# A change to a kernel

A Trainium2 kernel in Tile for eight cores. Each change is traced through the code before it is run; then its result is given, and at the end why.

## The inputs

From the reference program:

~~~python
kernel_name = 'mk_sandwich_d1_jaxref_r4_f5bb2b'
~~~

The reference program's inputs, by name, type and shape, before any split over the cores:

~~~text
L0_attn_x: bfloat16 [8, 512, 256]
L0_attn_Wqk_t: bfloat16 [256, 256]
L0_attn_Wv_t: bfloat16 [256, 256]
L0_attn_Wo_t: bfloat16 [256, 256]
L0_attn_tau_t: bfloat16 [16, 1, 1]
L0_attn_Wqk_c: bfloat16 [256, 256]
L0_attn_Wv_c: bfloat16 [256, 256]
L0_attn_Wo_c: bfloat16 [256, 256]
L0_attn_tau_c: bfloat16 [8, 1, 1]
L0_attn_ln1_w: bfloat16 [256]
L0_attn_ln1_b: bfloat16 [256]
L0_attn_ln2_w: bfloat16 [256]
L0_attn_ln2_b: bfloat16 [256]
L0_attn_gamma1: bfloat16 [256]
L0_attn_gamma2: bfloat16 [256]
L0_ffn_w_router: bfloat16 [256, 8]
L0_ffn_w1: bfloat16 [8, 256, 1024]
L0_ffn_b1: bfloat16 [8, 1024]
L0_ffn_w2: bfloat16 [8, 1024, 256]
L0_ffn_b2: bfloat16 [8, 256]
~~~

## The kernel

This version passes the check below. Parts that the changes do not touch are left out, as marked.

~~~python
import concourse.bass as bass
from concourse import mybir
from concourse.libnrt import TRN2_NUM_CORES_PER_NODE as NODE
from concourse.libnrt import PhysicalAddress, get_dma_mask_from_physical, logical_to_physical_core_id
BF = mybir.dt.bfloat16
F = mybir.dt.float32
U32 = mybir.dt.uint32
I16 = mybir.dt.int16
I32 = mybir.dt.int32
ET = mybir.EngineType
A = mybir.AluOpType
AF = mybir.ActivationFunctionType
X = mybir.AxisListType.X
# ... lines 14 to 18 left out
def mask(src, dst, node):
    return get_dma_mask_from_physical(phys(src, node), phys(dst, node))
def input_shard_spec():
    return {"L0_attn_x": (("core_a", "core_b", "hbm"), None, None)}
def kernel(tc, ins, outs):
    nc = tc.nc
    def behind(inst, prev):
        tc.add_manual_dep(inst.ins, prev.ins.name, mybir.DependencyInfo(mybir.DependencyClass.NoSync, mybir.DependencyReason.DATA))
    with tc.tile_pool(name="cp", bufs=1) as cp, tc.tile_pool(name="sp", bufs=2) as sp:
        ap_cm = tc.tile_pool(name="ap", bufs=2)
        wp = ap_cm.__enter__()
        pp_cm = tc.tile_pool(name="pp", bufs=1, space=bass.MemoryType.PSUM)
        pp = pp_cm.__enter__()
        n_ps = [0]
# ... lines 33 to 70 stand in the diff
            nc.sync.dma_start(out=w1[:, e, :, :], in_=ins["L0_ffn_w1"][e].rearrange("(k p) h -> p k h", p=128))
            nc.sync.dma_start(out=w2[:, e, :, :], in_=ins["L0_ffn_w2"][e].rearrange("(k p) h -> p k h", p=128))
        ident = cp.tile([128, 128], BF, name="ident")
        epst = cp.tile([128, 1], F, name="epst")
        eps2 = cp.tile([128, 1], F, name="eps2")
        wrm = wp.tile([128, 512], BF, name="wrm", bufs=1)
        qA = wp.tile([128, 4, 16, 32], BF, name="qA", bufs=1)
        qB = wp.tile([128, 4, 16, 32], BF, name="qB", bufs=1)
        V = wp.tile([128, 4, 16, 17], BF, name="V", bufs=1)
        onesF = wp.tile([128, 128], F, name="onesF", bufs=1)
        cmask = wp.tile([128, 128], F, name="cmask", bufs=1)
        iota8 = cp.tile([128, 4, 8], F, name="iota8")
        utri = cp.tile([128, 128], BF, name="utri")
        onesB = cp.tile([128, 128], BF, name="onesB")
        iota1 = cp.tile([128, 512], I16, name="iota1")
        every = cp.tile([128, 8, 4, 256], BF, name="every")
        xg = cp.tile([128, 2, 2, 1024], BF, name="xg")
        yeb = [cp.tile([128, 2, 1024], BF, name=f"ye{i}") for i in range(2)]
        mv0 = cp.tile([128, 4, 2], F, name="mv0")
        r0 = cp.tile([128, 4, 1], F, name="r0")
# ... lines 91 to 130 stand in the diff
                nc.vector.bn_aggr(out=mv0[:, t, :], in_=st[:])
# ... lines 132 to 189 stand in the diff
                nc.vector.tensor_tensor(out=rem[:, :, hs], in0=q2[:, :, hs], in1=col(qA, 16), op=A.subtract)
                nc.vector.tensor_copy(out=col(qA, 17), in_=rem[:, :, hs])
# ... lines 192 to 198 stand in the diff
                                            src[:, t, 4 * g : 4 * g + 4, :].rearrange("p h d -> p (h d)"), ident[:])
                nc.vector.tensor_copy(out=aT[:, g, :], in_=ps[:, 0:512])
                if act:
# ... lines 202 to 314 stand in the diff
        def bn(src, mv, t):
            st = sp.tile([128, 6], F, name="st", tag="st", bufs=4)
            nc.vector.bn_stats(out=st[:], in_=src)
            nc.vector.bn_aggr(out=mv[:, t, :], in_=st[:])
        def rs(h, r, var, scale=1.0):
            hs = slice(2 * h, 2 * h + 2)
            nc.scalar.activation(r[:, hs, :], var[:, hs, :], AF.Ln, bias=epst[:], scale=scale)
            nc.scalar.activation(r[:, hs, :], r[:, hs, :], AF.Exp, scale=-0.5)
# ... lines 323 to 336 stand in the diff
        vT = wp.tile([128, 2, 512], BF, name="vT", bufs=1)
        L = wp.tile([128, 2, 128], F, name="L", bufs=1)
        nmx = cp.tile([128, 2], F, name="nmx")
        Pc = wp.tile([128, 2, 128], BF, name="Pc", bufs=1)
        den = cp.tile([128, 2], F, name="den")
# ... lines 342 to 355 left out
        v4 = cp.tile([128, 4, 1], F, name="v4")
        pr = cp.tile([128, 4, 8], F, name="pr")
        ps_ = cp.tile([128, 4, 1], F, name="ps_")
        gw = cp.tile([128, 4, 2], F, name="gw")
        cnti = cp.tile([1, 32], I32, name="cnti")
# ... lines 361 to 368 stand in the diff
        shp = {}
        def shapes(key, eng, et):
            vals = regs(8, [et], 1, 512)
# ... lines 372 to 388 stand in the diff
                nc.tensor.matmul(Yv(t, 264), lhsT=attT[:, 1, tsl(t)], rhs=wo_t[:, 1, :], start=False, stop=True, skip_group_check=True)
            warm(6)
            bn(Yv(0), mv2, 0)
            bn(Yv(1), mv2, 1)
            rs(0, r2, mv2[:, :, 1:2])
            bn(Yv(2), mv2, 2)
            neg(0, nm2, mv2[:, :, 0:1], r2)
            bn(Yv(3), mv2, 3)
            tpp = [sm(BF), sm(BF)]
            def norm2(t):
                if t % 2 == 0:
                    nc.vector.tensor_scalar(out=xh[:, t, :], in0=Yv(t), scalar1=mv2[:, t, 0:1], scalar2=r2[:, t, :],
                                            op0=A.subtract, op1=A.mult)
                else:
                    nc.scalar.activation(xh[:, t, :], Yv(t), AF.Identity, scale=r2[:, t, :], bias=nm2[:, t, :])
                for k in range(2):
# ... lines 405 to 414 stand in the diff
                    for k in range(2):
                        nc.tensor.matmul(qps[:, i * 256 : i * 256 + 256], lhsT=lcT[:, k, tsl(2 * h + i)], rhs=wqk_c[:, k, :],
                                         start=k == 0, stop=k == 1)
                nc.vector.tensor_copy(out=qc[:, 2 * h, :], in_=qps[:, 0:256])
                nc.scalar.copy(out=qc[:, 2 * h + 1, :], in_=qps[:, 256:512])
# ... lines 420 to 432 left out
            for t in range(4):
                for m in range(2):
                    nc.tensor.matmul(gps[:, tsl(m)], lhsT=qc[:, t, tsl(m)], rhs=qc[:, t, tsl(m)], start=t == 0 and m == 0, stop=t == 3,
                                     skip_group_check=True)
            nc.vector.scalar_tensor_tensor(out=GI[:], in0=gps.rearrange("p (m c) -> p m c", m=2), scalar=-0.5,
                                           in1=ident[:].unsqueeze(1).to_broadcast([128, 2, 128]), op0=A.mult, op1=A.mult)
            vps = [sm(), sm()]
            for m in range(2):
                for k in range(2):
                    nc.tensor.matmul(vps[m][:], lhsT=wv_c[:, k, tsl(m)], rhs=lcT[:, k, :], start=k == 0, stop=k == 1)
                nc.scalar.copy(out=vT[:, m, :], in_=vps[m][:])
                if m == 0:
                    nc.tensor.matmul(gps, lhsT=onesF[:], rhs=GI[:].rearrange("p m c -> p (m c)"), start=False, stop=True,
                                     skip_group_check=True)
            warm(6)
            for m in range(2):
                nc.vector.scalar_tensor_tensor(out=L[:, m, :], in0=gps[:, tsl(m)], scalar=tauc[:, m : m + 1], in1=cmask[:],
                                               op0=A.mult, op1=A.add)
                nc.vector.tensor_reduce(out=nmx[:, m : m + 1], in_=L[:, m, :], axis=X, op=A.max, negate=True)
                nc.scalar.activation(Pc[:, m, :], L[:, m, :], AF.Exp, bias=nmx[:, m : m + 1], accum_out=den[:, m : m + 1])
            for m in range(2):
                nc.vector.reciprocal(out=den[:, m : m + 1], in_=den[:, m : m + 1])
                nc.vector.tensor_scalar(out=Pc[:, m, :], in0=Pc[:, m, :], scalar1=den[:, m : m + 1], scalar2=None, op0=A.mult)
                ps = sm()
                nc.tensor.matmul(ps[:, 0:264], lhsT=Pc[:, m, :], rhs=wo_c[:, m, :], start=True, stop=True)
                if m == 0:
                    nc.scalar.copy(out=PW[:, m, :], in_=ps[:, 0:264])
                else:
                    nc.vector.tensor_copy(out=PW[:, m, 0:128], in_=ps[:, 0:128])
                    nc.scalar.copy(out=PW[:, m, 128:264], in_=ps[:, 128:264])
# ... lines 463 to 474 left out
            def half4(h):
                hs = slice(2 * h, 2 * h + 2)
                neg(h, nm3, mv3[:, :, 0:1], r3)
                nc.vector.tensor_tensor(out=nmc[:, hs, :], in0=nm3[:, hs, :], in1=mv0[:, hs, 0:1], op=A.subtract)
            def nm4_(h):
                hs = slice(2 * h, 2 * h + 2)
# ... lines 481 to 496 left out
            for h in range(2):
                hs = slice(2 * h, 2 * h + 2)
# ... lines 499 to 512 left out
            ib = mif[:].unsqueeze(3).to_broadcast([128, 4, 2, 8])
# ... lines 514 to 521 left out
            for i in range(4):
                nc.tensor.matmul(pv, lhsT=onesB[:], rhs=sq[:, i, 1, :].unsqueeze(1).to_broadcast([128, 4, 16]), start=False, stop=i == 3,
                                 skip_group_check=True)
# ... lines 525 to 564 left out
        wp = ap_cm.__enter__()
        pp_cm = tc.tile_pool(name="fp", bufs=1, space=bass.MemoryType.PSUM, reuse_waits="tile")
        fp = pp_cm.__enter__()
        def ft(tag, bufs, dt=F):
            n_ps[0] += 1
            return fp.tile([128, 512 if dt == F else 1024], dt, name=f"f{n_ps[0]}", tag=tag, bufs=bufs)
        with tc.manual_schedule(engines=ALL):
            xes = {}
            def takeA(e):
                xes[e] = wp.tile([128, 2, 1024], BF, name="xe", tag="xe", bufs=3)
                nc.vector.tensor_copy(out=xes[e][:, :, 0:512], in_=xg[:, :, 0, bass.ds(sA[e], 512)])
            def takeB(e):
                nc.vector.tensor_copy(out=xes[e][:, :, bass.ds(cA[e], 512)], in_=xg[:, :, 1, bass.ds(sB[e], 512)])
# ... lines 578 to 581 left out
            for j in range(2):
# ... lines 583 to 585 left out
                if j == 0:
                    nc.scalar.copy(out=xg[:, 1, 0, 0:512], in_=gx[1][:])
                    nc.vector.tensor_copy(out=xg[:, 0, 0, 0:512], in_=gx[0][:])
                    takeA(0)
                else:
                    for k in range(2):
                        nc.scalar.copy(out=xg[:, k, 1, 256:512], in_=gx[2 + k][:, 256:512])
                        nc.vector.tensor_copy(out=xg[:, k, 1, 0:256], in_=gx[2 + k][:, 0:256])
            ptp = [ft("y", 2, BF), ft("y", 2, BF), ft("t", 2, BF), ft("t", 2, BF)]
            for q in range(4):
                for b in range(2):
                    for i in range(4):
                        sb = 2 * q + b
                        nc.tensor.transpose(ptp[q][:, b * 512 + i * 128 : b * 512 + i * 128 + 128],
                                            P[:, sb // 4, i, sb % 4 * 128 : sb % 4 * 128 + 128], ident[:])
# ... lines 601 to 605 left out
        def ffn1(e, m):
# ... lines 607 to 609 left out
            ps = ft("h", 4)
            for k in range(2):
                nc.tensor.matmul(ps[:].shape_from_register(pe), lhsT=w1[:, e, k, m * 128 : m * 128 + 128],
                                 rhs=xes[e][:, k, 0:512].shape_from_register(pe), start=k == 0, stop=k == 1)
            return nc.scalar.activation(hTs[e][:, m, :].shape_from_register(ac), ps[:].shape_from_register(ac), AF.Gelu_apprx_tanh,
                                        bias=vec[:, e * 8 + m : e * 8 + m + 1])
        def ffn2(e, k, ms):
            if 0 in ms:
                ypss[e, k] = ft("y", 2)
            yps, pe, dv = ypss[e, k], shp["pe"][e], shp["dve"][e]
            for m in ms:
                nc.tensor.matmul(yps[:].shape_from_register(pe), lhsT=w2[:, e, m, k * 128 : k * 128 + 128],
# ... lines 622 to 628 stand in the diff
        def pt(q):
            nc.vector.tensor_copy(out=PT[:, 2 * q : 2 * q + 2, :].rearrange("p s n -> p (s n)"), in_=ptp[q][:])
        wsl = wp.tile([128, NSB], F, name="wsl", bufs=1)
        ysb = wp.tile([128, NSB, 256], BF, name="ysb", bufs=1)
# ... lines 633 to 635 left out
        with tc.manual_schedule(engines=ALL):
            nc.scalar.copy(out=PT[:, 0:2, :].rearrange("p s n -> p (s n)"), in_=ptp[0][:])
            nc.scalar.copy(out=PT[:, 2:4, :].rearrange("p s n -> p (s n)"), in_=ptp[1][:])
            takeB(0)
            nc.vector.reduce_sum(out=ps_[:], in_=pr[:], axis=X)
            nc.vector.reciprocal(out=ps_[:], in_=ps_[:])
            pt(2)
            nc.vector.tensor_tensor(out=gw[:], in0=pr[:, :, 0:2], in1=ps_[:].to_broadcast([128, 4, 2]), op=A.mult)
            nc.vector.tensor_copy(out=gh[:, :, :, 0], in_=gw[:])
            nc.vector.tensor_tensor(out=gh[:, :, :, 1], in0=gw[:], in1=gh[:, :, :, 0], op=A.subtract)
            take(1)
            pt(3)
            for t in range(4):
                nc.gpsimd.tensor_scalar(out=x1[:, t, :], in0=x1[:, t, :], scalar1=nm3[:, t, :], scalar2=None, op0=A.add)
# ... lines 650 to 652 left out
            for sb in range(NSB):
                for i in range(4):
                    nc.tensor.matmul(wps[:, sb * 2 : sb * 2 + 2], lhsT=P[:, sb // 4, i, sb % 4 * 128 : sb % 4 * 128 + 128],
                                     rhs=gh[:, i, sb // 4, :], start=i == 0, stop=i == 3)
            nc.vector.reduce_sum(out=wsl[:], in_=wps[:, 0 : 2 * NSB].rearrange("p (s a) -> p s a", a=2), axis=X)
# ... lines 658 to 670 left out
            for k in range(2):
                for sb in range(NSB):
                    o = sb % 2 * 256 + k * 128
                    nc.tensor.transpose(tps[sb // 2][:, o : o + 128], yS[:, k, sb // 4, sb % 4 * 128 : sb % 4 * 128 + 128], ident[:])
            for sb in range(NSB):
                src, w_ = tps[sb // 2][:, sb % 2 * 256 : sb % 2 * 256 + 256], wsl[:, sb : sb + 1]
                if sb // 2 % 2 == 0:
                    nc.vector.tensor_scalar(out=ysb[:, sb, :], in0=src, scalar1=w_, scalar2=None, op0=A.mult)
# ... lines 679 to 714 left out
        with tc.collective(replica_groups=[list(range(8))], shared_outs=[every[:]], sems=4) as cc:
            cc.wait_entry_barrier(synchronizes=[every[:]])
            for arm in tc.SwitchCoreId([ET.Pool, ET.SP], n=2 * NODE):
                core, node = arm.logical % 8, arm.node_id_4
                base = arm.logical - core
                dst = PhysicalAddress.from_phys(phys(base, node))
                for t in range(4):
                    if core > 0:
                        cc.remote_dma(every[:, core, t, :], mine[:, t, :], remote_sem=cc.sems[t], pid=dst.pnc, routing_id=dst.rid,
# ... lines 724 to 727 left out
                    cc.wait_inc(cc.sems[t], sum(mask(base + c, base, node).bit_count() for c in range(1, 8)), acquire=[every[:, 1:8, t]])
# ... lines 729 to 731 left out
~~~

## The check

Each version is built for the chip and then run in the instruction-level simulator with its race detector on. The run must end, and the outputs must be finite and agree with the reference within bounds. A version can fail by a data race, a semaphore race, a deadlock, NaN or inf, wrong values, a read of memory that it has not written, or a refusal by the build. The simulator fills memory that was never written with NaN and refuses most reads of bytes that still belong to an earlier tile. Tile gives a tile its slot at its first write; tiles of one tag take their slots in the order in which the code first writes them, while other ready work may be reordered; a deadlock over slots is found when the kernel is built.

## Change 1, to the kernel above

~~~diff
--- before.py
+++ after.py
@@ -33,38 +33,47 @@
         def big(dt=F):
             n_ps[0] += 1
             return pp.tile([128, 1024 if dt == F else 2048], dt, name=f"big{n_ps[0]}", tag="big", bufs=3)
+        def one(tag, dt=F):
+            n_ps[0] += 1
+            return pp.tile([128, 512 if dt == F else 1024], dt, name=f"{tag}{n_ps[0]}", tag=tag, bufs=1)
         def sm(dt=F):
-            n_ps[0] += 1
-            return pp.tile([128, 512 if dt == F else 1024], dt, name=f"sm{n_ps[0]}", tag="sm", bufs=2)
+            return one("sa" if n_ps[0] % 2 else "sb", dt)
         x = cp.tile([128, 4, 256], BF, name="x")
-        nc.sync.dma_start(out=x[:], in_=ins["L0_attn_x"][0].rearrange("(p t) d -> p t d", t=4))
-        rows = cp.tile([88, 128], BF, name="rows")
+        xv = ins["L0_attn_x"][0].rearrange("(p t) d -> p t d", t=4)
+        nc.sync.dma_start(out=x[:, 0:2, :], in_=xv[:, 0:2, :])
+        nc.scalar.dma_start(out=x[:, 2:4, :], in_=xv[:, 2:4, :])
+        rows1 = cp.tile([4, 128], BF, name="rows1")
+        rows = cp.tile([84, 128], BF, name="rows")
         tau_b = cp.tile([128, 16], BF, name="tau_b")
         def loadw(name, dst):
             nc.sync.dma_start(out=dst, in_=ins[name].rearrange("(k p) e -> p k e", p=128))
+        def loadrow(dst, name):
+            nc.sync.dma_start(out=dst, in_=ins[name].rearrange("(k p) -> k p", p=128))
         wt = wp.tile([128, 2, 512], BF, name="wt", bufs=1)
+        nc.sync.dma_start(out=tau_b[:], in_=ins["L0_attn_tau_t"].rearrange("h a b -> (a b h)").partition_broadcast(128))
         loadw("L0_attn_Wqk_t", wt[:, :, 0:256])
-        nc.scalar.dma_start(out=tau_b[:], in_=ins["L0_attn_tau_t"].rearrange("h a b -> (a b h)").partition_broadcast(128))
-        for i, n in enumerate(["L0_attn_ln1_w", "L0_attn_ln1_b", "L0_attn_ln2_w", "L0_attn_ln2_b"]):
-            (nc.scalar if i < 2 else nc.sync).dma_start(out=rows[64 + 2 * i : 66 + 2 * i, :], in_=ins[n].rearrange("(k p) -> k p", p=128))
-        nc.scalar.dma_start(out=rows[0:64, :], in_=ins["L0_ffn_b1"].rearrange("e (m p) -> (e m) p", p=128))
-        nc.sync.dma_start(out=rows[72:88, :], in_=ins["L0_ffn_b2"].rearrange("e (k p) -> (e k) p", p=128))
+        loadrow(rows1[0:2, :], "L0_attn_ln1_w")
+        loadrow(rows1[2:4, :], "L0_attn_ln1_b")
         loadw("L0_attn_Wv_t", wt[:, :, 256:512])
+        wr = cp.tile([128, 2, 8], BF, name="wr")
+        loadw("L0_ffn_w_router", wr[:])
+        gam = wp.tile([128, 2, 256], BF, name="gam", bufs=1)
+        nc.sync.dma_start(out=gam[:, 0, :], in_=ins["L0_attn_gamma1"][:].partition_broadcast(128))
         wo_t = wp.tile([128, 2, 264], BF, name="wo_t", bufs=1)
         loadw("L0_attn_Wo_t", wo_t[:, :, 0:256])
-        gam = wp.tile([128, 2, 256], BF, name="gam", bufs=1)
-        nc.sync.dma_start(out=gam[:, 0, :], in_=ins["L0_attn_gamma1"][:].partition_broadcast(128))
         nc.sync.dma_start(out=gam[:, 1, :], in_=ins["L0_attn_gamma2"][:].partition_broadcast(128))
+        wo_c = wp.tile([128, 2, 264], BF, name="wo_c", bufs=1)
+        loadw("L0_attn_Wo_c", wo_c[:, :, 0:256])
+        tauc_b = cp.tile([128, 8], BF, name="tauc_b")
+        nc.sync.dma_start(out=tauc_b[:], in_=ins["L0_attn_tau_c"].rearrange("h a b -> (a b h)").partition_broadcast(128))
+        loadrow(rows[64:66, :], "L0_attn_ln2_w")
+        loadrow(rows[66:68, :], "L0_attn_ln2_b")
+        nc.sync.dma_start(out=rows[0:64, :], in_=ins["L0_ffn_b1"].rearrange("e (m p) -> (e m) p", p=128))
+        nc.sync.dma_start(out=rows[68:84, :], in_=ins["L0_ffn_b2"].rearrange("e (k p) -> (e k) p", p=128))
         wqk_c = wp.tile([128, 2, 256], BF, name="wqk_c", bufs=1)
         loadw("L0_attn_Wqk_c", wqk_c[:])
         wv_c = wp.tile([128, 2, 256], BF, name="wv_c", bufs=1)
         loadw("L0_attn_Wv_c", wv_c[:])
-        wo_c = wp.tile([128, 2, 264], BF, name="wo_c", bufs=1)
-        loadw("L0_attn_Wo_c", wo_c[:, :, 0:256])
-        tauc_b = cp.tile([128, 8], BF, name="tauc_b")
-        nc.sync.dma_start(out=tauc_b[:], in_=ins["L0_attn_tau_c"].rearrange("h a b -> (a b h)").partition_broadcast(128))
-        wr = cp.tile([128, 2, 8], BF, name="wr")
-        loadw("L0_ffn_w_router", wr[:])
         w1 = cp.tile([128, 8, 2, 1024], BF, name="w1")
         w2 = cp.tile([128, 8, 8, 256], BF, name="w2")
         for e in range(8):
@@ -91,40 +100,49 @@
         r1 = cp.tile([128, 4, 1], F, name="r1")
         nm1 = cp.tile([128, 4, 1], F, name="nm1")
         st16 = cp.tile([128, 16], F, name="st16")
-        vec = cp.tile([128, 88], F, name="vec")
+        vec1 = cp.tile([128, 4], F, name="vec1")
+        vec = cp.tile([128, 84], F, name="vec")
         xh = wp.tile([128, 4, 256], BF, name="xh", bufs=1)
+        xT = wp.tile([128, 2, 512], BF, name="xT", bufs=1)
         lnT = wp.tile([128, 2, 512], BF, name="lnT", bufs=1)
         sq_ = wp.tile([128, 4, 16, 16], F, name="sq_", bufs=1)
         q2 = cp.tile([128, 4, 16], F, name="q2")
         rem = cp.tile([128, 4, 16], F, name="rem")
         aT = wp.tile([128, 4, 512], BF, name="aT", bufs=1)
         bT = wp.tile([128, 4, 512], BF, name="bT", bufs=1)
-        def ln_transpose(src, iw, ib, name):
-            lnT = wp.tile([128, 2, 512], BF, name=name, bufs=1)
-            for k in range(2):
-                ps = sm(BF)
-                for t in range(4):
-                    nc.tensor.transpose(ps[:, t * 128 : t * 128 + 128], src[:, t, k * 128 : k * 128 + 128], ident[:])
-                nc.vector.tensor_copy(out=lnT[:, k, :], in_=ps[:, 0:512])
-            return lnT
+        y0h = wp.tile([128, 4, 256], BF, name="y0h", bufs=1)
+        y0l = wp.tile([128, 4, 256], BF, name="y0l", bufs=1)
+        Xc = cp.tile([128, 4, 8], F, name="Xc")
+        XR = cp.tile([128, 4, 8], F, name="XR")
+        csb = cp.tile([128, 8], F, name="csb")
+        tauc = cp.tile([128, 2], F, name="tauc")
+        att = wp.tile([128, 4, 256], BF, name="att", bufs=1)
+        attT = wp.tile([128, 2, 512], BF, name="attT", bufs=1)
+        Yb = []
+        def Yv(t, n=256):
+            return Yb[t // 2][:, (t % 2) * 512 : (t % 2) * 512 + n]
+        def tsl(t):
+            return slice(t * 128, t * 128 + 128)
         with tc.manual_schedule(engines={ET.PE, ET.DVE, ET.Activation, ET.Pool}):
             nc.scalar.preload_act_table_set("natural_log_exp_and_others")
             nc.vector.memset(wrm[:], 0.0)
             nc.gpsimd.memset(ident[:], 1.0)
+            nc.gpsimd.affine_select(out=ident[:], in_=ident[:], compare_op=A.is_equal, fill=0.0, base=0,
+                                    pattern=[[-1, 128]], channel_multiplier=1)
             nc.gpsimd.memset(epst[:], EPS)
             nc.gpsimd.memset(eps2[:], EPS * EPS)
-            nc.gpsimd.affine_select(out=ident[:], in_=ident[:], compare_op=A.is_equal, fill=0.0, base=0,
-                                    pattern=[[-1, 128]], channel_multiplier=1)
             nc.vector.memset(qA[:, :, :, 16:32], 0.0)
             nc.vector.memset(qA[:, :, :, 19:22], -0.5)
-            nc.vector.memset(qB[:, :, :, 16:32], 0.0)
-            nc.vector.memset(qB[:, :, :, 16:19], -0.5)
             nc.vector.memset(V[:, :, :, 16:17], 1.0)
-            scr = big()
+            nc.gpsimd.memset(qB[:, :, :, 16:32], 0.0)
+            nc.gpsimd.memset(qB[:, :, :, 16:19], -0.5)
+            scr = one("sa")
             def warm0(n, cols=512):
                 for _ in range(n):
                     nc.tensor.matmul(scr[:, 0:cols], lhsT=wrm[:, 0:128], rhs=wrm[:, 0:cols], start=True, stop=True)
-            warm0(12)
+            warm0(5)
+            xl = big(BF)
+            xps, lps = xl[:, 0:1024], xl[:, 1024:2048]
             for t in range(4):
                 st = sp.tile([128, 6], F, name="st", tag="st", bufs=4)
                 nc.vector.bn_stats(out=st[:], in_=x[:, t, :])
@@ -132,58 +150,57 @@
                 if t == 1:
                     nc.vector.tensor_scalar(out=st16[:], in0=tau_b[:], scalar1=-0.25, scalar2=1e-30, op0=A.mult, op1=A.max)
                     nc.vector.scalar_tensor_tensor(out=st16[:], in0=tau_b[:], scalar=0.25, in1=st16[:], op0=A.mult, op1=A.max)
-            nc.scalar.activation(st16[:], st16[:], AF.Ln)
-            nc.scalar.activation(st16[:], st16[:], AF.Exp, scale=0.5)
+                    nc.scalar.activation(st16[:], st16[:], AF.Ln)
+                    nc.scalar.activation(st16[:], st16[:], AF.Exp, scale=0.5)
+                for k in range(2):
+                    nc.tensor.transpose(xps[:, k * 512 + t * 128 : k * 512 + t * 128 + 128], x[:, t, k * 128 : k * 128 + 128], ident[:])
+            for k in range(2):
+                nc.scalar.copy(out=xT[:, k, :], in_=xps[:, k * 512 : k * 512 + 512])
             nc.scalar.activation(r1[:], mv0[:, :, 1:2], AF.Ln, bias=eps2[:], scale=1.0 + EPS)
             nc.scalar.activation(r1[:], r1[:], AF.Exp, scale=-0.5)
             nc.vector.scalar_tensor_tensor(out=nm1[:], in0=mv0[:, :, 0:1], scalar=-1.0, in1=r1[:], op0=A.mult, op1=A.mult)
-            vps = sm(BF)
-            nc.tensor.transpose(vps[:, 0:88], rows[:], ident[0:88, 0:88])
+            warm0(2)
+            vps = one("sb", BF)
+            nc.tensor.transpose(vps[:, 0:4], rows1[:], ident[0:4, 0:4])
+            warm0(2)
             for k in range(2):
                 wv_ = wt[:, k, 0:256].rearrange("p (h d) -> p h d", d=16)
                 nc.gpsimd.tensor_tensor(out=wv_, in0=wv_, in1=st16[:].unsqueeze(2).to_broadcast([128, 16, 16]), op=A.mult)
-            lps = [sm(BF), big(BF)]
-            for h in range(2):
-                for t in (2 * h, 2 * h + 1):
-                    if t % 2 == 0:
-                        nc.vector.tensor_scalar(out=xh[:, t, :], in0=x[:, t, :], scalar1=r1[:, t, :], scalar2=nm1[:, t, :],
-                                                op0=A.mult, op1=A.add)
-                    else:
-                        nc.scalar.activation(xh[:, t, :], x[:, t, :], AF.Identity, scale=r1[:, t, :], bias=nm1[:, t, :])
-                if h == 0:
-                    nc.vector.tensor_copy(out=vec[:], in_=vps[:, 0:88])
+            for t in range(4):
+                if t % 2 == 0:
+                    nc.vector.tensor_scalar(out=xh[:, t, :], in0=x[:, t, :], scalar1=r1[:, t, :], scalar2=nm1[:, t, :],
+                                            op0=A.mult, op1=A.add)
+                else:
+                    nc.scalar.activation(xh[:, t, :], x[:, t, :], AF.Identity, scale=r1[:, t, :], bias=nm1[:, t, :])
+            nc.vector.tensor_copy(out=vec1[:], in_=vps[:, 0:4])
             for h in range(2):
                 for t in (2 * h, 2 * h + 1):
                     for k in range(2):
-                        o = k * 256 + t % 2 * 128
-                        nc.tensor.transpose(lps[h][:, o : o + 128], xh[:, t, k * 128 : k * 128 + 128], ident[:])
+                        o = h * 512 + k * 256 + t % 2 * 128
+                        nc.tensor.transpose(lps[:, o : o + 128], xh[:, t, k * 128 : k * 128 + 128], ident[:])
                 hs = slice(256 * h, 256 * h + 256)
-                nc.vector.tensor_scalar(out=lnT[:, 0, hs], in0=lps[h][:, 0:256], scalar1=vec[:, 64:65], scalar2=vec[:, 66:67],
-                                        op0=A.mult, op1=A.add)
-                nc.scalar.activation(lnT[:, 1, hs], lps[h][:, 256:512], AF.Identity, scale=vec[:, 65:66], bias=vec[:, 67:68])
+                nc.vector.tensor_scalar(out=lnT[:, 0, hs], in0=lps[:, h * 512 : h * 512 + 256], scalar1=vec1[:, 0:1],
+                                        scalar2=vec1[:, 2:3], op0=A.mult, op1=A.add)
+                nc.scalar.activation(lnT[:, 1, hs], lps[:, h * 512 + 256 : h * 512 + 512], AF.Identity, scale=vec1[:, 1:2],
+                                     bias=vec1[:, 3:4])
             nc.scalar.activation(r0[:], mv0[:, :, 1:2], AF.Ln, bias=epst[:])
             nc.scalar.activation(r0[:], r0[:], AF.Exp, scale=-0.5)
+            warm0(1)
+            vp = big()
             pj = big()
             def proj(ps, w, n):
                 for t in range(4):
                     for k in range(2):
                         nc.tensor.matmul(ps[:, t * n : t * n + n], lhsT=lnT[:, k, t * 128 : t * 128 + 128], rhs=w[:, k, :],
                                          start=k == 0, stop=k == 1)
-            def qnat(c, h, eng):
-                src = pj[:, c * 512 + 256 * h : c * 512 + 256 * h + 256].rearrange("p (t h d) -> p t h d", t=2, d=16)
-                ts, hs = slice(2 * h, 2 * h + 2), slice(8 * c, 8 * c + 8)
-                if c == 0:
-                    nc.scalar.copy(out=qA[:, ts, hs, 0:16], in_=src)
-                    nc.scalar.activation(sq_[:, ts, hs, :], qA[:, ts, hs, 0:16], AF.Square)
-                else:
-                    nc.vector.tensor_copy(out=qA[:, ts, hs, 0:16], in_=src)
-                    nc.gpsimd.tensor_tensor(out=sq_[:, ts, hs, :], in0=qA[:, ts, hs, 0:16], in1=qA[:, ts, hs, 0:16], op=A.mult)
-                nc.vector.tensor_copy(out=qB[:, ts, hs, 0:16], in_=src)
-            def qsum(c, h):
-                ts, hs = slice(2 * h, 2 * h + 2), slice(8 * c, 8 * c + 8)
-                nc.vector.reduce_sum(out=q2[:, ts, hs], in_=sq_[:, ts, hs, :], axis=X)
-            def qsplit(c):
-                hs = slice(8 * c, 8 * c + 8)
+            def pq(g):
+                return pj[:, 256 * g : 256 * g + 256].rearrange("p (t h d) -> p t h d", t=4, d=16)
+            def hsl(g):
+                return slice(4 * g, 4 * g + 4)
+            def qsum(g):
+                nc.vector.reduce_sum(out=q2[:, :, hsl(g)], in_=sq_[:, :, hsl(g), :], axis=X)
+            def qsplit(g, n=1):
+                hs = slice(4 * g, 4 * g + 4 * n)
                 def col(q, i):
                     return q[:, :, hs, i : i + 1].rearrange("p t h o -> p t (h o)")
                 nc.vector.tensor_copy(out=col(qA, 16), in_=q2[:, :, hs])
@@ -192,7 +209,7 @@
                 nc.vector.tensor_tensor(out=col(qA, 18), in0=rem[:, :, hs], in1=col(qA, 17), op=A.subtract)
                 nc.vector.tensor_copy(out=qB[:, :, hs, 19:22], in_=qA[:, :, hs, 16:19])
             def abT(g, act):
-                ps = sm(BF)
+                ps = one("sb", BF)
                 for j, src in enumerate((qA, qB)):
                     for t in range(4):
                         nc.tensor.transpose(ps[:, j * 512 + t * 128 : j * 512 + t * 128 + 128],
@@ -202,113 +219,220 @@
                     nc.scalar.copy(out=bT[:, g, :], in_=ps[:, 512:1024])
                 else:
                     nc.vector.tensor_copy(out=bT[:, g, :], in_=ps[:, 512:1024])
-            proj(pj[:, 0:512], wt[:, :, 0:128], 128)
-            for h in range(2):
-                qnat(0, h, None)
-                qsum(0, h)
-            proj(pj[:, 512:1024], wt[:, :, 128:256], 128)
-            vp = big()
+            proj(pj[:, 0:256], wt[:, :, 0:64], 64)
+            nc.vector.tensor_copy(out=qA[:, :, hsl(0), 0:16], in_=pq(0))
+            nc.scalar.copy(out=qB[:, :, hsl(0), 0:16], in_=pq(0))
+            nc.scalar.activation(sq_[:, :, hsl(0), :], qA[:, :, hsl(0), 0:16], AF.Square)
+            proj(pj[:, 256:512], wt[:, :, 64:128], 64)
             proj(vp, wt[:, :, 256:512], 256)
-            warm0(3)
+            nc.vector.tensor_copy(out=qA[:, :, hsl(1), 0:16], in_=pq(1))
+            qsum(0)
             qsplit(0)
+            for t in range(4):
+                nc.scalar.copy(out=V[:, t, :, 0:16], in_=vp[:, t * 256 : t * 256 + 256].rearrange("p (h d) -> p h d", d=16))
+            for g in (2, 3):
+                proj(pj[:, 256 * g : 256 * g + 256], wt[:, :, 64 * g : 64 * g + 64], 64)
+            warm0(1)
             abT(0, True)
-            abT(1, False)
-            for t in range(4):
-                nc.vector.tensor_copy(out=V[:, t, :, 0:16], in_=vp[:, t * 256 : t * 256 + 256].rearrange("p (h d) -> p h d", d=16))
+            for g in (2, 3):
+                nc.vector.tensor_copy(out=qA[:, :, hsl(g), 0:16], in_=pq(g))
             nc.gpsimd.memset(onesB[:], 1.0)
-            nc.gpsimd.memset(onesF[:], 1.0)
-            nc.gpsimd.memset(cmask[:], -1e30)
-            for hh in range(4):
-                nc.gpsimd.memset(cmask[32 * hh : 32 * hh + 32, 32 * hh : 32 * hh + 32], 0.0)
-            for e in range(8):
-                nc.gpsimd.memset(iota8[:, :, e : e + 1], float(e))
-            nc.gpsimd.memset(utri[:], 1.0)
-            nc.gpsimd.affine_select(out=utri[:], in_=utri[:], compare_op=A.is_gt, fill=0.0, base=0,
-                                    pattern=[[1, 128]], channel_multiplier=-1)
-            nc.gpsimd.iota(iota1[:], pattern=[[1, 512]], base=0, channel_multiplier=0)
-        def second_half():
-            for h in range(2):
-                qnat(1, h, None)
-                qsum(1, h)
-            qsplit(1)
-            abT(2, False)
-            abT(3, False)
+            def sqp(g):
+                nc.gpsimd.tensor_tensor(out=sq_[:, :, hsl(g), :], in0=qA[:, :, hsl(g), 0:16], in1=qA[:, :, hsl(g), 0:16], op=A.mult)
+            sqp(1)
             for k in range(2):
                 nc.gpsimd.tensor_tensor(out=wo_t[:, k, 0:256], in0=wo_t[:, k, 0:256], in1=gam[:, 0, :], op=A.mult)
+            sqp(2)
+            sqp(3)
+            for k in range(2):
                 nc.gpsimd.tensor_tensor(out=wo_c[:, k, 0:256], in0=wo_c[:, k, 0:256], in1=gam[:, 1, :], op=A.mult)
-        y0h = wp.tile([128, 4, 256], BF, name="y0h", bufs=1)
-        y0l = wp.tile([128, 4, 256], BF, name="y0l", bufs=1)
-        Xc = cp.tile([128, 4, 8], F, name="Xc")
-        XR = cp.tile([128, 4, 8], F, name="XR")
-        csb = cp.tile([128, 8], F, name="csb")
-        tauc = cp.tile([128, 2], F, name="tauc")
-        def side():
-            y0 = wp.tile([128, 4, 256], F, name="y0", bufs=1)
-            for t in range(4):
-                nc.vector.tensor_scalar(out=y0[:, t, :], in0=x[:, t, :], scalar1=mv0[:, t, 0:1], scalar2=r0[:, t, :],
-                                        op0=A.subtract, op1=A.mult)
-                nc.gpsimd.tensor_copy(out=y0h[:, t, :], in_=y0[:, t, :])
-                nc.gpsimd.tensor_tensor(out=y0l[:, t, :], in0=y0[:, t, :], in1=y0h[:, t, :], op=A.subtract)
-            nc.gpsimd.memset(xg[:, :, :, 512:1024], 0.0)
-            for i in range(2):
-                nc.gpsimd.memset(yeb[i][:], 0.0)
-            for hh in range(4):
-                nc.vector.tensor_scalar(out=tauc[32 * hh : 32 * hh + 32, :], in0=tauc_b[32 * hh : 32 * hh + 32, hh:8:4],
-                                        scalar1=2.0 * 512.0 ** -0.5, scalar2=None, op0=A.mult)
-            xT = ln_transpose(x, None, None, "xT")
-            ps = sm()
-            for t in range(4):
+            PS, E = {}, {}
+            def S(u):
+                g, n = divmod(u, 5)
+                ps = big()
+                PS[u] = ps
+                def mm(hh, jb, o, c0):
+                    p = 32 * hh
+                    w = 512 - c0
+                    nc.tensor.matmul(ps[:, o : o + w], lhsT=aT[p : p + 32, g, jb * 128 : jb * 128 + 128],
+                                     rhs=bT[p : p + 32, g, c0:512], start=True, stop=True)
+                if n == 0:
+                    for hh in range(4):
+                        mm(hh, 2, 256 * hh, 256)
+                else:
+                    for i in range(2):
+                        hh = 2 * ((n - 1) // 2) + i
+                        if n % 2:
+                            mm(hh, 0, 512 * i, 0)
+                        else:
+                            mm(hh, 1, 512 * i, 128)
+                            mm(hh, 3, 512 * i + 384, 384)
+            def ex(u):
+                E[u] = wp.tile([128, 1024], BF, name="E", tag="E", bufs=10)
+                nc.scalar.activation(E[u][:], PS[u][:], AF.Exp, scale=2.0)
+            def up(g, hh, jb, ib):
+                n = 1 + 2 * (hh // 2)
+                if jb == 2:
+                    return E[5 * g], 256 * hh + 128 * (ib - 2)
+                if jb == 0:
+                    return E[5 * g + n], 512 * (hh % 2) + 128 * ib
+                if jb == 1:
+                    return E[5 * g + n + 1], 512 * (hh % 2) + 128 * (ib - 1)
+                return E[5 * g + n + 1], 512 * (hh % 2) + 384
+            lowb = {}
+            def T(u):
+                g, n = divmod(u, 5)
+                hp = 2 * ((n - 1) // 2)
+                if n == 0:
+                    blocks = [(hh, 2, 3) for hh in range(4)]
+                elif n % 2:
+                    blocks = [(hp + i, 0, b) for i in range(2) for b in (1, 2, 3)]
+                else:
+                    blocks = [(hp + i, 1, b) for i in range(2) for b in (2, 3)]
+                ps = one("sb", BF)
+                Lt = wp.tile([128, 768], BF, name="Lt", tag="Lt", bufs=7)
+                for q, (hh, a, b) in enumerate(blocks):
+                    e, o = up(g, hh, a, b)
+                    nc.tensor.transpose(ps[:, q * 128 : q * 128 + 128], e[:, o : o + 128], ident[:])
+                    lowb[g, hh, b, a] = (Lt, q * 128)
+                w = len(blocks) * 128
+                nc.vector.tensor_copy(out=Lt[:, 0:w], in_=ps[:, 0:w])
+            avt = {}
+            def AV(g, hp):
+                if hp == 0:
+                    avt[g] = one("sa")
+                avv = avt[g][:, 0:272].rearrange("p (t h d) -> p t h d", t=4, h=4)
+                for hh in (2 * hp, 2 * hp + 1):
+                    for ib in range(4):
+                        for jb in range(4):
+                            e, o = up(g, hh, jb, ib) if jb <= ib else lowb[g, hh, jb, ib]
+                            nc.tensor.matmul(avv[:, ib, hh, :], lhsT=e[:, o : o + 128], rhs=V[:, jb, 4 * g + hh, :],
+                                             start=jb == 0, stop=jb == 3)
+                av = avv[:, :, 2 * hp : 2 * hp + 2, :]
+                rc = wp.tile([128, 4, 2, 1], F, name="rc", tag="rc")
+                nc.vector.reciprocal(out=rc[:], in_=av[:, :, :, 16:17])
+                c0 = g * 64 + hp * 32
+                nc.vector.tensor_tensor(out=att[:, :, c0 : c0 + 32].rearrange("p t (h d) -> p t h d", h=2),
+                                        in0=av[:, :, :, 0:16], in1=rc[:].to_broadcast([128, 4, 2, 16]), op=A.mult)
+            def attT_(k):
+                ps = one("sb", BF)
+                for t in range(4):
+                    nc.tensor.transpose(ps[:, tsl(t)], att[:, t, k * 128 : k * 128 + 128], ident[:])
+                if k == 0:
+                    nc.vector.tensor_copy(out=attT[:, 0, :], in_=ps[:, 0:512])
+                else:
+                    nc.vector.tensor_copy(out=attT[:, k, 0:256], in_=ps[:, 0:256])
+                    nc.scalar.copy(out=attT[:, k, 256:512], in_=ps[:, 256:512])
+            def ypre(h):
+                Yb.append(big())
+                for t in (2 * h, 2 * h + 1):
+                    nc.tensor.matmul(Yv(t), lhsT=ident[:], rhs=y0h[:, t, :], start=True, stop=False, skip_group_check=True)
+                    nc.tensor.matmul(Yv(t), lhsT=ident[:], rhs=y0l[:, t, :], start=False, stop=False, skip_group_check=True)
+                    nc.tensor.matmul(Yv(t, 264), lhsT=attT[:, 0, tsl(t)], rhs=wo_t[:, 0, :], start=False, stop=False, skip_group_check=True)
+            def chain(g, n=1):
+                for q in range(g, g + n):
+                    nc.vector.tensor_copy(out=qB[:, :, hsl(q), 0:16], in_=qA[:, :, hsl(q), 0:16])
+                    qsum(q)
+                qsplit(g, n)
+            def residual():
+                y0 = sq_[:].rearrange("p t h d -> p t (h d)")
+                for t in range(4):
+                    nc.vector.tensor_scalar(out=y0[:, t, :], in0=x[:, t, :], scalar1=mv0[:, t, 0:1], scalar2=r0[:, t, :],
+                                            op0=A.subtract, op1=A.mult)
+                    nc.gpsimd.tensor_copy(out=y0h[:, t, :], in_=y0[:, t, :])
+                    nc.gpsimd.tensor_tensor(out=y0l[:, t, :], in0=y0[:, t, :], in1=y0h[:, t, :], op=A.subtract)
+            def router():
+                ps = one("sb")
+                for t in range(4):
+                    for k in range(2):
+                        nc.tensor.matmul(ps[:, t * 8 : t * 8 + 8], lhsT=xT[:, k, t * 128 : t * 128 + 128], rhs=wr[:, k, :],
+                                         start=k == 0, stop=k == 1)
                 for k in range(2):
-                    nc.tensor.matmul(ps[:, t * 8 : t * 8 + 8], lhsT=xT[:, k, t * 128 : t * 128 + 128], rhs=wr[:, k, :],
-                                     start=k == 0, stop=k == 1)
-            for k in range(2):
-                nc.tensor.matmul(ps[:, 32:40], lhsT=onesB[:], rhs=wr[:, k, :], start=k == 0, stop=k == 1)
-            nc.vector.tensor_copy(out=csb[:], in_=ps[:, 32:40])
-            for t in range(4):
-                nc.vector.tensor_scalar(out=XR[:, t, :], in0=csb[:], scalar1=mv0[:, t, 0:1], scalar2=None, op0=A.mult)
-            nc.vector.tensor_tensor(out=Xc[:].rearrange("p t e -> p (t e)"), in0=ps[:, 0:32],
-                                    in1=XR[:].rearrange("p t e -> p (t e)"), op=A.subtract)
-            nc.vector.tensor_tensor(out=XR[:], in0=Xc[:], in1=r0[:].to_broadcast([128, 4, 8]), op=A.mult)
-            for w in (wo_t, wo_c):
+                    nc.tensor.matmul(ps[:, 32:40], lhsT=onesB[:], rhs=wr[:, k, :], start=k == 0, stop=k == 1)
+                nc.vector.tensor_copy(out=csb[:], in_=ps[:, 32:40])
+                for t in range(4):
+                    nc.vector.tensor_scalar(out=XR[:, t, :], in0=csb[:], scalar1=mv0[:, t, 0:1], scalar2=None, op0=A.mult)
+                nc.vector.tensor_tensor(out=Xc[:].rearrange("p t e -> p (t e)"), in0=ps[:, 0:32],
+                                        in1=XR[:].rearrange("p t e -> p (t e)"), op=A.subtract)
+                nc.vector.tensor_tensor(out=XR[:], in0=Xc[:], in1=r0[:].to_broadcast([128, 4, 8]), op=A.mult)
+            def wext(w, n):
                 wT = wp.tile([128, 2, 256], BF, name="wT", tag="wT")
-                ps = sm(BF)
+                ps = one("sb", BF)
                 for k in range(2):
                     for j in range(2):
                         nc.tensor.transpose(ps[:, j * 256 + k * 128 : j * 256 + k * 128 + 128], w[:, k, j * 128 : j * 128 + 128], ident[:])
                 nc.vector.tensor_copy(out=wT[:].rearrange("p j d -> p (j d)"), in_=ps[:, 0:512])
-                ps = sm()
+                return wT
+            def wext2(w, wT):
+                ps = one("sb")
                 for k in range(2):
                     for j in range(2):
                         nc.tensor.matmul(ps[:, k * 8 : k * 8 + 8], lhsT=wT[:, j, k * 128 : k * 128 + 128], rhs=wr[:, j, :],
                                          start=j == 0, stop=j == 1)
                 nc.vector.tensor_copy(out=w[:, :, 256:264], in_=ps[:, 0:16].rearrange("p (k e) -> p k e", e=8))
-        att = wp.tile([128, 4, 256], BF, name="att", bufs=1)
-        for g in range(4):
-            if g == 1:
-                second_half()
-                side()
-            av = sm()
-            avv = av[:, 0:272].rearrange("p (t h d) -> p t h d", t=4, h=4)
-            for hp in range(2):
-                Es = []
-                for jb in range(4):
-                    ps = big()
-                    for i in range(2):
-                        o = 32 * (2 * hp + i)
-                        nc.tensor.matmul(ps[:, i * 512 : i * 512 + 512], lhsT=aT[o : o + 32, g, jb * 128 : jb * 128 + 128],
-                                         rhs=bT[o : o + 32, g, :], start=True, stop=True)
-                    E = wp.tile([128, 2, 512], BF, name="E", tag="E", bufs=10)
-                    nc.scalar.activation(E[:].rearrange("p a n -> p (a n)"), ps[:], AF.Exp, scale=2.0)
-                    Es.append(E)
+            wTs = {}
+            def consts1():
+                for hh in range(4):
+                    nc.vector.tensor_scalar(out=tauc[32 * hh : 32 * hh + 32, :], in0=tauc_b[32 * hh : 32 * hh + 32, hh:8:4],
+                                            scalar1=2.0 * 512.0 ** -0.5, scalar2=None, op0=A.mult)
+                nc.gpsimd.memset(onesF[:], 1.0)
+                nc.gpsimd.memset(cmask[:], -1e30)
+                for hh in range(4):
+                    nc.gpsimd.memset(cmask[32 * hh : 32 * hh + 32, 32 * hh : 32 * hh + 32], 0.0)
+                for e in range(8):
+                    nc.gpsimd.memset(iota8[:, :, e : e + 1], float(e))
+                nc.gpsimd.memset(utri[:], 1.0)
+                nc.gpsimd.affine_select(out=utri[:], in_=utri[:], compare_op=A.is_gt, fill=0.0, base=0,
+                                        pattern=[[1, 128]], channel_multiplier=-1)
+                nc.gpsimd.iota(iota1[:], pattern=[[1, 512]], base=0, channel_multiplier=0)
                 for i in range(2):
-                    for ib in range(4):
-                        for jb in range(4):
-                            nc.tensor.matmul(avv[:, ib, 2 * hp + i, :], lhsT=Es[jb][:, i, ib * 128 : ib * 128 + 128],
-                                             rhs=V[:, jb, 4 * g + 2 * hp + i, :], start=jb == 0, stop=jb == 3)
-            rc = wp.tile([128, 4, 4, 1], F, name="rc", tag="rc")
-            nc.vector.reciprocal(out=rc[:], in_=avv[:, :, :, 16:17])
-            nc.vector.tensor_tensor(out=att[:, :, g * 64 : g * 64 + 64].rearrange("p t (h d) -> p t h d", h=4),
-                                    in0=avv[:, :, :, 0:16], in1=rc[:].to_broadcast([128, 4, 4, 16]), op=A.mult)
+                    nc.gpsimd.memset(yeb[i][:], 0.0)
+                nc.gpsimd.memset(xg[:, :, :, 512:1024], 0.0)
+            def vecs():
+                ps = one("sb", BF)
+                nc.tensor.transpose(ps[:, 0:84], rows[:], ident[0:84, 0:84])
+                nc.vector.tensor_copy(out=vec[:], in_=ps[:, 0:84])
+            side = {
+                1: [lambda: abT(1, False)],
+                3: [lambda: chain(2, 2)],
+                5: [lambda: abT(2, False), residual],
+                7: [lambda: abT(3, False)],
+                9: [router, consts1],
+                11: [lambda: wTs.update(t=wext(wo_t, "t"))],
+                13: [lambda: wext2(wo_t, wTs["t"]), vecs],
+                15: [lambda: wTs.update(c=wext(wo_c, "c")), lambda: attT_(0)],
+                17: [lambda: wext2(wo_c, wTs["c"])],
+            }
+            for u in range(3):
+                S(u)
+            chain(1)
+            ex(0)
+            ex(1)
+            avq = []
+            for u in range(1, 20, 2):
+                for v in (u + 2, u + 3):
+                    if v < 20:
+                        S(v)
+                for v in (u + 1, u + 2):
+                    if v < 20:
+                        ex(v)
+                now, avq = avq, []
+                T(u - 1)
+                for a in now[0:1]:
+                    AV(*a)
+                T(u)
+                for a in now[1:]:
+                    AV(*a)
+                for v in (u - 1, u):
+                    if v % 5 in (2, 4):
+                        avq.append((v // 5, v % 5 // 2 - 1))
+                for f in side.get(u, ()):
+                    f()
+            ypre(0)
+            ypre(1)
+            for a in avq:
+                AV(*a)
+            attT_(1)
         def lntiles(name):
             return (cp.tile([128, 4, 2], F, name="mv" + name), cp.tile([128, 4, 1], F, name="r" + name),
                     cp.tile([128, 4, 1], F, name="nm" + name))
@@ -323,14 +447,10 @@
         def neg(h, nmr, mean, r):
             hs = slice(2 * h, 2 * h + 2)
             nc.vector.scalar_tensor_tensor(out=nmr[:, hs, :], in0=mean[:, hs, :], scalar=-1.0, in1=r[:, hs, :], op0=A.mult, op1=A.mult)
-        Yb = [big(), big()]
-        def Yv(t, n=256):
-            return Yb[t // 2][:, (t % 2) * 512 : (t % 2) * 512 + n]
         gb = big()
         def warm(n, cols=512):
             for _ in range(n):
                 nc.tensor.matmul(gb[:, 512 : 512 + cols], lhsT=ident[:], rhs=wt[:, 0, 0:cols], start=True, stop=True, skip_group_check=True)
-        attT = wp.tile([128, 2, 512], BF, name="attT", bufs=1)
         lcT = wp.tile([128, 2, 512], BF, name="lcT", bufs=1)
         qc = wp.tile([128, 4, 256], BF, name="qc", bufs=1)
         GI = wp.tile([128, 2, 128], F, name="GI", bufs=1)
@@ -361,8 +481,6 @@
         cntf = cp.tile([1, 32], F, name="cntf")
         gg = cp.tile([128, 4, 2], F, name="gg")
         sq = ss[:].rearrange("p t a j e -> p t a (j e)")
-        def tsl(t):
-            return slice(t * 128, t * 128 + 128)
         def regs(lo, engines, mn, mx_):
             return nc.values_load_multi_w_load_instructions(cnti[0:1, lo : lo + 8], engines=engines, min_val=mn, max_val=mx_,
                                                             skip_runtime_bounds_check_because=WHY)[1]
@@ -372,17 +490,6 @@
             shp[key] = [eng.shape_register(e) for e in range(8)]
             for e0 in range(0, 8, 4):
                 eng.move_shape(shp[key][e0 : e0 + 4], [[(1, vals[e])] for e in range(e0, e0 + 4)])
-        for k in range(2):
-            ps = sm(BF)
-            for t in range(4):
-                nc.tensor.transpose(ps[:, tsl(t)], att[:, t, k * 128 : k * 128 + 128], ident[:])
-            nc.vector.tensor_copy(out=attT[:, k, 0:256], in_=ps[:, 0:256])
-            nc.scalar.copy(out=attT[:, k, 256:512], in_=ps[:, 256:512])
-            if k == 0:
-                for t in range(4):
-                    nc.tensor.matmul(Yv(t), lhsT=ident[:], rhs=y0h[:, t, :], start=True, stop=False, skip_group_check=True)
-                    nc.tensor.matmul(Yv(t), lhsT=ident[:], rhs=y0l[:, t, :], start=False, stop=False, skip_group_check=True)
-                    nc.tensor.matmul(Yv(t, 264), lhsT=attT[:, 0, tsl(t)], rhs=wo_t[:, 0, :], start=False, stop=False, skip_group_check=True)
         ALL = {ET.PE, ET.DVE, ET.Activation}
         with tc.manual_schedule(engines=ALL):
             for t in range(4):
@@ -405,10 +512,10 @@
                     o = k * 256 + t % 2 * 128
                     nc.tensor.transpose(tpp[t // 2][:, o : o + 128], xh[:, t, k * 128 : k * 128 + 128], ident[:])
             def evac2(h):
-                nc.vector.tensor_scalar(out=lcT[:, 0, h * 256 : h * 256 + 256], in0=tpp[h][:, 0:256], scalar1=vec[:, 68:69],
-                                        scalar2=vec[:, 70:71], op0=A.mult, op1=A.add)
-                nc.scalar.activation(lcT[:, 1, h * 256 : h * 256 + 256], tpp[h][:, 256:512], AF.Identity, scale=vec[:, 69:70],
-                                     bias=vec[:, 71:72])
+                nc.vector.tensor_scalar(out=lcT[:, 0, h * 256 : h * 256 + 256], in0=tpp[h][:, 0:256], scalar1=vec[:, 64:65],
+                                        scalar2=vec[:, 66:67], op0=A.mult, op1=A.add)
+                nc.scalar.activation(lcT[:, 1, h * 256 : h * 256 + 256], tpp[h][:, 256:512], AF.Identity, scale=vec[:, 65:66],
+                                     bias=vec[:, 67:68])
             def qk2(h):
                 qps = sm()
                 for i in range(2):
@@ -622,7 +729,7 @@
                                  rhs=hTs[e][:, m, :].shape_from_register(pe), start=m == 0, stop=m == 7)
             if 7 in ms:
                 nc.vector.tensor_scalar(out=yeb[e % 2][:, k, 0:512].shape_from_register(dv), in0=yps[:].shape_from_register(dv),
-                                        scalar1=vec[:, 72 + e * 2 + k : 73 + e * 2 + k], scalar2=None, op0=A.add)
+                                        scalar1=vec[:, 68 + e * 2 + k : 69 + e * 2 + k], scalar2=None, op0=A.add)
         def give(e, k0, k1):
             nc.vector.tensor_copy(out=yS[:, k0:k1, 0, bass.ds(sA[e], 512)], in_=yeb[e % 2][:, k0:k1, 0:512])
             nc.vector.tensor_copy(out=yS[:, k0:k1, 1, bass.ds(sB[e], 512)], in_=yeb[e % 2][:, k0:k1, bass.ds(cA[e], 512)])
~~~

### Trace

1. Hunks in order.
 - PSUM helper: `sm` (one tag, 2 bufs) becomes tags `sa` and `sb`, 1 buf each; `big` stays at 3.
 - Loads: x is split over two queues; `rows` becomes `rows1` (4 rows) and `rows` (84 rows); DMA order changes.
 - Prologue: new `xT`, `vec1`; `ln_transpose` goes; `scr` moves to `sa`; `xl` is one big tile holding `xps` and `lps`; some memsets move to Pool.
 - Projection: per group of 4 heads, 64 columns each.
 - Attention: moved into the manual schedule; only upper score blocks are computed (`S`, `ex`), lower ones are transposed (`T`, tag `Lt`, 7 bufs), then `AV`.
 - Side work is spread by dictionary; `Yb`, `attT` and `tsl` move up.
 - Last hunks: column indices into `vec`.

2. PSUM space. `big` is 1024 fp32 = 4 KiB = 2 banks, times 3 = 6 banks; `sa` and `sb` take 2 KiB each. Total is 8 banks, exactly the PSUM. The BF variants (2048 and 1024 elements) have the same bytes. Fits.

3. Do the renumbered vectors agree? `rows` has b1 at 0:64, ln2_w at 64:66, ln2_b at 66:68, b2 at 68:84. `evac2` reads 64, 66, 65, 67; `ffn2` reads `68 + e * 2 + k`, last 83. `rows1` has w at 0:2, b at 2:4; the lnT lines read 0, 2, 1, 3. All written by DMAs to those names and transposed by `vps` and `vecs`. Agrees.

4. Big slots. `xl`, `pj`, `vp` hold three. `xl` is last read by the lnT evacuations, `vp` by the V copies, `pj` by the `pq(2)`, `pq(3)` copies, all ahead of `S(0)`. S(0), S(1), S(2) fill three; ex(0) and ex(1) precede S(3), S(4) on u=1; ex(2), ex(3) precede S(5), S(6) on u=3. On u=17, S(19) follows ex(16). `ypre` takes two tiles after ex(19), and `gb` the third. No instruction waits on a later one.

5. Single-buffer tags. `scr` holds `sa` until the last `warm0(1)`, ahead of AV(0,0) at u=5. AV runs (0,0) at 5, (0,1) at 7, (1,0) at 9, (1,1) at 11, (2,0) at 15, (2,1) at 17, (3,0) at 19, (3,1) after the loop. Each `avt[g]` ends before the next starts. In the first schedule every `sb` tile but `vps` is written and read inside one helper, and `vps` is read before `abT(0)`. Consecutive `sm` calls alternate, since each `one` adds 1, so `tpp` and `vps` get both tags. The later hidden uses cannot be counted, as those lines are left out.

6. `E`, 10 slots: ex(10) at u=9 needs one of E[0..9]; AV(0,1) at u=7 has finished group 0. ex(15) at u=13 follows AV(1,1) at u=11. `Lt`, 7 slots: at T(6) live are 0, 3, 4, 5, 6; AV(0,1) precedes T(7). At u=13 live are 10 to 13. No slot cycle.

7. Block algebra. For n=0, `mm(hh, 2, 256 * hh, 256)` fills 4×256; odd n fills 2×512; even n fills 2×(384+128). All 1024 columns that `ex` reads are written. `up(g,hh,2,3)` is 256hh+128, inside that block; jb=1 subtracts one block for c0=128; jb=3 is at 384. `lowb[g, hh, b, a]` holds the transpose of block (a,b), read as `lowb[g, hh, jb, ib]` with jb>ib. The widest `T` is 6×128=768, the size of `Lt`. The score is q·q minus the two half norms, so symmetric. Values hold.

8. Producers for the groups. S(5) is issued at u=3, after `abT(1)` at the end of u=1; S(10) at u=7, after `abT(2)` at u=5; S(15) at u=13, after `abT(3)` at u=7. `chain(1)` reads `sq_` group 1 from `sqp(1)`; `chain(2, 2)` at u=3 reads the rest, and `residual` reuses `sq_` as y0 only at u=5. `qB[16:32]` is set on Pool ahead of the `qsplit` writes to 19:22, ordered by Tile. `wext2(wo_t, ...)` at u=13 fills 256:264 before `ypre`. `attT_(0)` at u=15 needs groups 0 and 1, finished at u=11. Each read has its writer.

9. PE row tiles. `mm` uses `lhsT=aT[p : p + 32, ...]` with `p = 32 * hh`, so each head lands in its own 32-row tile. In the earlier code the two heads wrote `ps[:, i * 512 : i * 512 + 512]`, one bank per row tile. Is that kept?
 - Odd n: hh=0 writes 0:512, bank 0; hh=1 writes 512:1024, bank 1. Kept.
 - Even n: hh=0 writes 0:384 and 384:512, both bank 0 and the same row tile; hh=1 likewise in bank 1. Kept.
 - n=0: hh=0 writes 0:256 and hh=1 writes 256:512. A bank is 512 fp32, so both are in bank 0; hh=2 and hh=3 share bank 1. Not kept.

10. Does anything order those pairs? The four matmuls are back to back in `for hh in range(4)`, all on PE, with nothing between them. Tile gives two TensorE instructions on one bank queue order only, which is not enough across row tiles. The Trainium skill's page "TensorE: Matmul & The Clock Gate" says matmuls in different row groups run concurrently, starting about 4 ns apart. "PSUM — Partial Sum Buffer" says different row tiles may not write one bank at the same time; it measured error 1004 from four fp32 columns up. Here each writes 256 columns on all 128 partitions, so all four quadrants are shared. Disjoint columns do not help: the collision goes by bank × quadrant. The first occurrence is S(0), and it repeats at S(5), S(10), S(15).

11. Other neighbours. The K=4 transpose of `rows1` (row tile 0) writes `sb` between `warm0` matmuls that write `sa`; different banks. `AV` and `T` contract over all 128 rows, so they have no second row tile. `xps` and `lps` are in separate banks of `xl`. `proj` groups sharing a bank of `pj` open and close one at a time, and the reads between them are serialized per bank. No further fault.

12. Weighing: slots, indices and values close. The one open fault is the n=0 unit, where neighbouring row tiles write one PSUM bank with nothing ordering them, met at S(0) on every schedule. The doubt is whether the check flags same-engine writes to disjoint columns. The forecast is a PSUM bank conflict.

Verdict before the run: it fails with a data race (chance of passing: 37 in 100).

### Result

The version failed with a data race.

~~~text
concourse.bass_interp.WorkerRaceCondition: Worker process crashed during simulation: 1 (exit code 1), 2 (exit code 1), 4 (exit code 1), 5 (exit code 1), 6 (exit code 1), 8 (exit code 1)
Worker 1 raised bass_rust.PsumBankConflict: PSUM bank conflict (core 0): PE WRITE(big7_350) and the earlier PE WRITE(big7_350) both use PSUM bank 1, partitions 0-31, and nothing orders them: the earlier instruction is PE instruction #154 and engine PE is only synchronized with PE instructions through #152. PSUM collision: two Tensor Engine matmuls from different row tiles (stationary operands at SBUF partitions 0 and 32, tiling mode 32x128) write the same PSUM bank quadrant (partitions 0-127 and 0-127) without ordering. The PE array runs different row tiles of one tiling mode concurrently; on  [cut]
Prior Instruction I-351 :  PE Matmult wait:S[Activation_88]>=19 out=[dt.float32@big7_350_set:[[1024, 128], [1, 256]]] in=[dt.bfloat16@bT_186_set+256:[[2048, 32], [1, 256]], dt.bfloat16@aT_185_set+256:[[2048, 32], [1, 128]]] start_tensor_calc=True stop_tensor_calc=True tile_size=(32, 128) tile_position=(0, 0) ldweights=False  layer=timed_kernel
Current Instruction I-352 :  PE Matmult out=[dt.float32@big7_350_set+256:[[1024, 128], [1, 256]]] in=[dt.bfloat16@bT_186_set+65792:[[2048, 32], [1, 256]], dt.bfloat16@aT_185_set+65792:[[2048, 32], [1, 128]]] start_tensor_calc=True stop_tensor_calc=True tile_size=(32, 128) tile_position=(32, 0) ldweights=False  layer=timed_kernel
Prior Instruction Traceback:
File "kernel.py", line 407, in kernel
S(u)
File "kernel.py", line 261, in S
mm(hh, 2, 256 * hh, 256)
File "kernel.py", line 257, in mm
nc.tensor.matmul(ps[:, o : o + w], lhsT=aT[p : p + 32, g, jb * 128 : jb * 128 + 128],
F
~~~

## Trying a fix

Steps 9 and 10 found this. I-351 and I-352 are the `hh = 0` and `hh = 1` matmuls of `mm(hh, 2, 256 * hh, 256)`: tile positions (0, 0) and (32, 0), outputs at +0 and +256 of `big7_350`, one bank. This repair is to order each bank's two heads.

~~~diff
--- before.py
+++ after.py
@@ -258,5 +258,7 @@
                                      rhs=bT[p : p + 32, g, c0:512], start=True, stop=True)
                 if n == 0:
-                    for hh in range(4):
+                    for hh in (0, 2, 1, 3):
+                        if hh == 1:
+                            nc.vector.tensor_copy(out=ps[:, 256:1024:512], in_=ps[:, 0:1024:512])
                         mm(hh, 2, 256 * hh, 256)
                 else:
~~~

The copy reads a column of heads 0 and 2, then writes one in the columns of heads 1 and 3, which their `start=True` matmuls overwrite. PE therefore waits on DVE, and DVE on both earlier writers; values and block offsets stay. No space is added, and every new wait points to earlier code, so no cycle is expected. The risks are a second fault behind this one in the large rewrite and a detector blind to the order through DVE. Chance of passing: 77 in 100.

The patched version passed the check.

The run confirms that waiting through DVE orders the two row tiles of each bank for the check; the patched version was not run on a chip. The patch cures the fault and keeps the whole change. It adds slightly more order than needed: one copy covers both banks, so head 1 also waits for head 2. Given up is the overlap of heads 1 and 3 with heads 0 and 2. No other printed unit needs mending.

## Why change 1 failed

The rule comes from the skill page "PSUM — Partial Sum Buffer": different row tiles of TensorE in one tiling mode may not write the same PSUM bank and quadrant without ordering. Before the change, each score tile held two heads of 512 columns, so each row tile had a bank to itself and needed no wait.

A chip would fail here too: the same page measured error 1004 for such writes from four fp32 columns up.

The trace in hindsight. Steps 9 and 10 decided it, and they hold. Step 12's doubt whether same-engine writes to disjoint columns are flagged is settled: they are, when they come from different row tiles of one tiling mode, share a bank and quadrant, and nothing orders them. Step 5 left the later `sm` uses uncounted because of left-out lines; the patched version passed with those tags unchanged. The trace named no second fault, and the run showed none.

To carry over. When a change repacks matmuls whose operands start at different 32-partition offsets into a shared PSUM tile, work out the bank of each output from its column offset and check that no two row tiles of one tiling mode write the same bank in the same 32-partition quadrant without a wait or an explicit drain between them.
